# A change to a kernel

A Trainium2 kernel in raw Bass. Each change is traced through the code before it is run; then its result is given, and at the end why.

## The inputs

The reference program's inputs, by name, type and shape:

~~~text
x: float32 [6250, 256]
src: int32 [206250]
dst: int32 [206250]
L0_gnn_W: float32 [256, 256]
L0_gnn_att_src: float32 [4, 64]
L0_gnn_att_dst: float32 [4, 64]
L0_gnn_bias: float32 [256]
L0_ffn_ln_w: float32 [256]
L0_ffn_ln_b: float32 [256]
L0_ffn_W: float32 [256, 256]
L0_ffn_b: float32 [256]
~~~

## The kernel

This version passes the check below. Parts that the changes do not touch are left out, as marked.

~~~python
import itertools
import concourse.bass as bass
from concourse import mybir
from contextlib import ExitStack
F32 = mybir.dt.float32
I32 = mybir.dt.int32
I16 = mybir.dt.int16
U32 = mybir.dt.uint32
U16 = mybir.dt.uint16
BF16 = mybir.dt.bfloat16
ALU = mybir.AluOpType
ACT = mybir.ActivationFunctionType
AX = mybir.AxisListType
N, C, H, HID = 6250, 256, 4, 64
E_IN = 206250
P = 128
NT = -(-N // P)
NODES = P * NT
FULL = N // NT
REST = N - FULL * NT
assert FULL == P - 1
HR = HID + 1
SUMS = H * HR
ROW = SUMS + H
T = 13
STEPS = 124
CW = T * STEPS
EPAD = P * CW
E_LAST = E_IN - (P - 1) * CW
assert 0 < E_LAST <= CW
R = 4
TURNS = STEPS // R
assert TURNS * R == STEPS
L = T + 1
FLY = 6
LATE = STEPS - 5
SB = 403
NSB = EPAD // SB
assert NSB * SB == EPAD and NSB == 4 * P and CW == 4 * SB
NS = NT + 1
BATCH = [0, 2, 5, *range(10, NS + 1, 5)]
assert BATCH[-1] == NS
RL = 14
QT = 7
NQ = NT // QT
assert NQ * QT == NT
NEG = -1.0e30
SLOPE = 0.2
EPS = 1e-5
PAD_DST = 8191
ITERS = 30
CH = 2
NC = -(-NT // CH)
SHORT = NT - (NC - 1) * CH
assert CH == 2 and SHORT == 1
FT = [0, 4, 8, 14, 21, 28, 35, 42, NT]
NF = len(FT) - 1
FRONT = 3
JOIN = FT[FRONT] // CH
assert FT[FRONT] == CH * JOIN
OWN_ACT = [2, 2, 3]
assert all(b - a == QT for a, b in zip(FT[FRONT:], FT[FRONT + 1:]))
HS = 100.0
class Plan:
    def __init__(self, fetch, pace, below, share, norm, own, scale, step, mean, root, ready, every):
        n = QT
        self.at = dict(fetch=(fetch, pace, n), below=(below, 1, 1), share=(share, 1, 1), norm=(norm, 1, 1), own=(own, step, n),
                       scale=(scale, step, n), join=(scale + 1, step, n), both=(scale + 2, step, n),
                       spread=(scale + 3, step, n), mean=(mean, 1, 1), root=(root, 1, 1), ready=(ready, every, n))
# ... lines 70 to 76 stand in the diff
def due(q, stage):
    for b, plan in PLANS.items():
        first, every, count = plan.at[stage]
        i = q.n - first
        if 0 <= i < every * count and i % every == 0:
            return b, i // every
# ... lines 83 to 101 stand in the diff
        left[j] -= 1
        last[j] = q
    return made
ORDER = passes()
SEEN = {}
FORMER = []
for q, j in enumerate(ORDER):
    FORMER.append(SEEN.get(j))
    SEEN[j] = q
RT, RX, RV, G3 = 3, 5, 15, 3
assert RV % G3 == 0 and FAR0 % G3 == 0 and ALL % G3 == 0
FAR = [q >= FAR0 and q % 3 != 2 and j != NC - 1 for q, j in enumerate(ORDER)]
def tally(marks):
    return list(itertools.accumulate(int(m) for m in marks))
def ring_tally(marks, ring):
    seen, of = [0] * ring, []
    for q, m in enumerate(marks):
        seen[q % ring] += int(m)
        of.append(seen[q % ring])
    return of
NEARS = tally(not f for f in FAR)
FARS = tally(FAR)
SENT = ring_tally(FAR, RT)
TURNED = ring_tally(FAR, RX)
ROOTS = [q + 1 if q < FAR0 else FAR0 + (q - FAR0) // G3 + 1 for q in range(ALL)]
AHEAD, BEHIND = 3, 2
DONE = {q + BEHIND + 2: j for j, q in SEEN.items()}
FINISHED = {DONE[d]: n + 1 for n, d in enumerate(sorted(DONE))}
SPACED = 3
def stores():
    at, free = {}, 0
    for q, j in sorted((q, j) for j, q in SEEN.items()):
        step = q + BEHIND + 6
        if q < ALL - WIDE:
            step = max(step, free)
            free = step + SPACED
        at[step] = j
    assert len(at) == NC
    return at
STORES = stores()
class At:
    def __init__(self, n):
        self.n = n
        self.runs = 0 <= n < ALL
        if self.runs:
            self.j, self.far = ORDER[n], FAR[n]
            self.w = SHORT if self.j == NC - 1 else CH
            self.u, self.v, self.t, self.x = n % RX, n % RV, n % RT, NEARS[n] % 2
    def on(self, d):
        return At(self.n + d)
class Chain:
    def __init__(self, eng, sem):
        self.eng, self.sem, self.base, self.n, self.reg = eng, sem, 0, 0, 0
    def add(self, ins):
        self.n += 1
        return ins.then_inc(self.sem, 1)
    def mark(self):
        return self.base + self.n
    def wait(self, mark=None):
        self.eng.wait_ge(self.sem, self.reg + (self.mark() if mark is None else mark))
def turns(eng, count, body, chain=None, written=1):
    for i in range(written):
        start = chain.n if chain else 0
        body(i)
    if written == count:
        return
    if chain:
        per = chain.n - start
        chain.base, chain.n = chain.base + chain.n, 0
    with eng.Fori(written, count) as i:
        if chain:
            chain.reg = (i - written) * per
        body(i)
    if chain:
        assert chain.n == per
        chain.base, chain.n, chain.reg = chain.base + per * (count - written), 0, 0
def back(i, u, lag, ring):
    turns_back = (max(lag - u, 0) + ring - 1) // ring
    if isinstance(i, int) and i < turns_back:
        return None
    return i - turns_back, u - lag + turns_back * ring
def schedule(stages, ring):
    def body(i):
        for u in range(ring):
            for stage, lag in stages:
                at = back(i, u, lag, ring)
# ... lines 188 to 190 left out
def drain(stages, ring, steps):
    for extra in range(max(lag for _, lag in stages)):
        for stage, lag in stages:
            if lag > extra:
                k = steps + extra - lag
# ... lines 196 to 963 left out
def scan_ffn(nc, sem, res, dram, out, s_merged):
# ... lines 965 to 967 left out
    with ExitStack() as ctx:
# ... lines 969 to 972 left out
        th, h1, hs = (sb(n, [P, RT, CH * C]) for n in ("th", "h1", "hs"))
        h2, h2T = (sb(n, [P, RX, CH * C]) for n in ("h2", "h2T"))
        turned = nc.dram_tensor("turned", (RX, P, 2 * CH * C), U16).ap()
        apart = sb("apart", [P, 2, 2, QT, H])
# ... lines 977 to 980 left out
        cst = sb("cst", [P, RV, CH, 9])
        cmv = sb("cmv", [P, RV, CH, 2])
        rs = sb("rs", [P, RV, CH])
        nmean = sb("nmean", [P, NT])
        psum = ctx.enter_context(nc.psum_tensor("ps", [P, 8 * 512], F32))
        assert FT[1] * C == 2 * 512 == (FT[2] - FT[1]) * C and (FT[3] - FT[2]) * C == 3 * 512
# ... lines 987 to 1003 left out
        s_added = sem("s_added")
# ... lines 1005 to 1025 left out
        def chunk_rows(ap, j, w):
            return ap[:, j * CH:j * CH + w, :].rearrange("p a c -> p (a c)")
        def iterate(step, after):
            for q in range(ALL + after):
                step(At(q))
        def pieces(b):
            n = FT[b + 1] - FT[b]
            if b == FRONT - 1:
                return [(0, QT - n // 2, 0, n // 2), (1, QT - n // 2, n // 2, n)]
            return [(b % 2, 0, 0, n)]
        def tiles_before(b):
            return QT * (b - FRONT)
        def sync(sp):
            def own_rows(b):
                t0, t1 = FT[b:b + 2]
# ... lines 1041 to 1043 left out
                wait_count(sp, s_turned[q.u], 16 * (TURNED[q.n] - 1))
                sp.dma_start(turned[q.u, :, :], hs[:, q.t, :].bitcast(U16)).then_inc(s_sent[q.t], 16)
            def turn(q):
                sp.wait_ge(s_sent[q.t], 16 * SENT[q.n])
                wait_count(sp, s_prod, q.n + 1 - RX)
                sp.dma_start_transpose(h2T[:, q.u, :].bitcast(U16).rearrange("p (b n) -> p b n", n=2 * P),
                                       turned[q.u, :, :].rearrange("p (l c) -> (p l) c", l=2)).then_inc(s_turned[q.u], 16)
            parts = [0]
            def store(j):
                sp.wait_ge(s_fin, FINISHED[j])
                for p0, p1, t0, t1, rows in node_rows(out, j * CH, min((j + 1) * CH, NT)):
                    sp.dma_start(rows, X[p0:p1, t0:t1, :]).then_inc(s_out, 16)
                    parts[0] += 1
            sp.wait_ge(s_merged, 16)
            for b in range(FRONT + 2):
                if b == 2:
                    sp.wait_ge(s_scaled, 1)
                if b > 2:
                    sp.wait_ge(s_agg, b - 2)
                own_rows(b)
            def own_row(b, i):
                t = FT[b] + i
                sp.wait_ge(s_joined, tiles_before(b - 2) + i + 1)
                sp.dma_start(own[:, b % 2, i, :], haug.rearrange("(p i) c -> p i c", i=NT)[:, t, :]).then_inc(s_own[b], 16)
            loads = {}
            for b in range(FRONT + 2, NF):
                first, every, count = PLANS[b - 2].at["join"]
                for i in range(count):
                    loads[first + every * i + 4] = b, i
            def step(p):
                if p.runs and p.far:
                    send(p)
                q = p.on(-1)
                if q.runs and q.far:
                    turn(q)
                if p.n in loads:
                    own_row(*loads[p.n])
                if p.n in STORES:
                    store(STORES[p.n])
            iterate(step, BEHIND + 7)
            sp.wait_ge(s_out, 16 * parts[0])
        def gpsimd(pool):
            pool.wait_ge(s_merged, 16)
            ch = Chain(pool, s_pffn)
            g = nc.gpsimd
            def end_row(b, i):
                t = FT[b] + i
                wait_count(pool, s_S[t % FLY], 16 * (t // FLY))
                if i == 0 and FRONT <= b < FRONT + 2:
                    pool.wait_ge(s_scaled, FRONT)
                if i == 0 and b >= FRONT + 2:
                    pool.wait_ge(s_weighted, tiles_before(b - 1))
                n, slot, first, _ = next(piece for piece in pieces(b) if piece[2] <= i < piece[3])
                pool.indirect_dma_start(out=S[:, n, slot + i - first, :], out_offset=None, in_=sums[:, :],
                                        in_offset=bass.IndirectOffsetOnAxis(ap=end_idx[:, t:t + 1], axis=0),
                                        ).then_inc(s_S[t % FLY], 16)
            def roots(b):
                t0, t1 = FT[b:b + 2]
                pool.wait_ge(s_x1var, b + 1)
                ch.add(g.tensor_tensor(rstd[:, t0:t1], ve[:, t0:t1], half_neg[:, t0:t1], ALU.pow))
                ch.wait()
                g.tensor_tensor(nmr[:, t0:t1], rstd[:, t0:t1], nmean[:, t0:t1], ALU.mult).then_inc(s_x1root, 1)
            def own_tile(b, i):
                if i == 0:
                    pool.wait_ge(s_own[b], 16 if b < FRONT + 2 else 16 * QT)
                    pool.wait_ge(s_part, b + 1)
                o = own[:, b % 2, i, 0:SUMS].rearrange("p (h f) -> p h f", h=H)[:, :, 0:HID]
                g.tensor_tensor(o, o, part[:, b % 2, 1, i, :].unsqueeze(2).to_broadcast([P, H, HID]), ALU.mult).then_inc(s_ownt, 1)
            def add(q):
                pool.wait_ge(s_tanh, q.n + 1)
                wait_count(pool, s_silu, q.n + 1 - RT)
                pool.nop(nofuse=True)
                n = q.w * C
                g.tensor_tensor(h1[:, q.t, 0:n], chunk_rows(Hs, q.j, q.w), th[:, q.t, 0:n], ALU.add).then_inc(s_add, 1)
            def root(q, count):
                last = q.n + count - 1
                pool.wait_ge(s_ve, last + 1)
                wait_count(pool, s_aff, last + 1 - RV)
                of = slice(q.v, q.v + count)
                g.tensor_tensor(rs[:, of, :], cmv[:, of, :, 1], half_neg[:, 0:count * CH].rearrange("p (a c) -> p a c", c=CH),
# ... lines 1124 to 1132 stand in the diff
            root(At(0), 1)
# ... lines 1134 to 1145 stand in the diff
                if due(p, "root"):
                    roots(due(p, "root")[0])
                if p.runs:
                    add(p)
                if due(p, "own"):
                    own_tile(*due(p, "own"))
                q = p.on(-3)
                if 4 <= q.n < FAR0:
                    root(q, 1)
                if q.n >= FAR0 and q.n % G3 == G3 - 1:
                    root(q.on(1 - G3), G3)
            iterate(step, 3)
        def scalar(act):
            def shares(b):
                act.wait_ge(s_below, b + 1)
                n = FT[b + 1] - FT[b]
                nc.scalar.activation(share[:, b % 2, :, 0:n, :], apart[:, b % 2, :, 0:n, :], ACT.Tanh, scale=0.5).then_inc(s_share, 1)
            def own_tile(b, i):
                if i == 0:
                    act.wait_ge(s_own[b], 16)
                    act.wait_ge(s_part, b + 1)
                for h in range(H):
                    o = own[:, b % 2, i, h * HR:h * HR + HID]
                    last = nc.scalar.activation(o, o, ACT.Copy, scale=part[:, b % 2, 1, i, h:h + 1])
                return last
            def normalise(b, i):
                t = FT[b] + i
                if i == 0:
                    act.wait_ge(s_x1root, b + 1)
                last = nc.scalar.activation(Hs[:, t, :], X[:, t, :], ACT.Identity,
                                            scale=rstd[:, t:t + 1], bias=nmr[:, t:t + 1])
                if t % CH or t == NT - 1:
                    last.then_inc(s_norm, 1)
            def front_own(b):
# ... lines 1180 to 1187 stand in the diff
                act.wait_ge(s_add, q.n + 1)
                wait_count(act, s_ve, q.n + 1 - RX)
                if q.n >= RX:
                    before = q.n - RX
                    if FAR[before]:
                        act.wait_ge(s_split, FARS[before])
                    else:
                        act.wait_ge(s_xp, NEARS[before])
                nc.scalar.activation(h2[:, q.u, 0:n], h1[:, q.t, 0:n], ACT.Silu, scale=1.0 / HS).then_inc(s_silu, 1)
            def copy_t(q):
                n = q.w * C
                act.wait_ge(s_xp, NEARS[q.n])
                wait_count(act, s_prod, q.n + 1 - RX)
                nc.scalar.activation(h2T[:, q.u, 0:n], ps_x[q.x][:, 0:n], ACT.Copy).then_inc(s_h2T, 1)
            def split(q):
                act.wait_ge(s_silu, q.n + 1)
                wait_count(act, s_sent[q.t], 16 * (SENT[q.n] - 1))
                nc.scalar.activation(hs[:, q.t, :].bitcast(U16).rearrange("p (l c) -> p l c", l=2),
                                     h2[:, q.u, :].bitcast(U16).rearrange("p (c l) -> p l c", l=2), ACT.Copy).then_inc(s_split, 1)
            def tanh(q):
                n = q.w * C
                if FORMER[q.n] is None:
                    act.wait_ge(s_norm, q.j + 1)
                else:
                    act.wait_ge(s_aff, FORMER[q.n] + 1)
                wait_count(act, s_add, q.n + 1 - RT)
                act.nop(nofuse=True)
# ... lines 1215 to 1246 stand in the diff
                    tanh(p)
                q = p.on(-2)
# ... lines 1249 to 1258 stand in the diff
            dve.wait_ge(s_merged, 16)
            ch = Chain(dve, s_dffn)
            v = nc.vector
            ch.add(v.memset(cst[:, :, :, 6:8], 0.0))
            ch.add(v.memset(cst[:, :, :, 8:9], C * EPS))
            ch.wait()
            def shares(b):
                t0, t1 = FT[b:b + 2]
                i, n = b % 2, t1 - t0
                for q in range(FLY):
                    dve.wait_ge(s_S[q], 16 * ((t1 - q + FLY - 1) // FLY))
                for m, slot, i0, i1 in pieces(b):
                    gathered, alone = S[:, m, slot:slot + i1 - i0, SUMS:ROW], eself[:, t0 + i0:t0 + i1, :]
                    v.tensor_tensor(apart[:, i, 0, i0:i1, :], gathered, alone, ALU.subtract)
                    last = v.tensor_tensor(apart[:, i, 1, i0:i1, :], alone, gathered, ALU.subtract)
                last.then_inc(s_below, 1)
            def norms(b):
                i, n = b % 2, FT[b + 1] - FT[b]
                d = den[:, i, 0:n, :]
                dve.wait_ge(s_share, b + 1)
                ch.add(v.tensor_scalar(share[:, i, :, 0:n, :], share[:, i, :, 0:n, :], 1.0, None, ALU.add))
                ch.wait()
                for m, slot, i0, i1 in pieces(b):
                    ch.add(v.tensor_tensor(den[:, i, i0:i1, :], S[:, m, slot:slot + i1 - i0, HID:SUMS:HR], share[:, i, 0, i0:i1, :], ALU.mult))
                ch.wait()
                ch.add(v.tensor_tensor(d, d, share[:, i, 1, 0:n, :], ALU.add))
                ch.wait()
                ch.add(v.reciprocal(d, d))
                ch.wait()
                if b >= FRONT:
                    v.tensor_tensor(ps_part[:, i, :, :], share[:, i, 0, :, :], d, ALU.mult)
                    v.tensor_tensor(part[:, i, 1, :, :], share[:, i, 1, :, :], d, ALU.mult).then_inc(s_part, 1)
                    return
                v.tensor_tensor(part[:, i, :, 0:n, :], share[:, i, :, 0:n, :], d.unsqueeze(1).to_broadcast([P, 2, n, H]),
                                ALU.mult).then_inc(s_part, 1)
            def tile_heads(ap, width):
                return ap[:, :, 0:H * width].rearrange("p t (h f) -> p t h f", h=H)[:, :, :, 0:HID]
            def weighted(to, rows, b, a, i0, i1):
                return v.tensor_tensor(tile_heads(to, HID if a == 0 else HR), tile_heads(rows, HR),
                                       part[:, b % 2, a, i0:i1, :].unsqueeze(3).to_broadcast([P, i1 - i0, H, HID]), ALU.mult)
            def gathered(b):
                for m, slot, i0, i1 in pieces(b):
                    last = weighted(Hs[:, FT[b] + i0:FT[b] + i1, :], S[:, m, slot:slot + i1 - i0, :], b, 0, i0, i1)
                return last
            def gathered_tile(b, i):
                return v.tensor_tensor(ps_m.rearrange("p (h f) -> p h f", h=H), S[:, b % 2, i, 0:SUMS].rearrange("p (h f) -> p h f", h=H)[:, :, 0:HID],
                                       ps_part[:, b % 2, i, :].unsqueeze(2).to_broadcast([P, H, HID]), ALU.mult)
            def joined(b, i):
                to = ps_m.rearrange("p (h f) -> p h f", h=H)
                return v.tensor_tensor(to, to, own[:, b % 2, i, 0:SUMS].rearrange("p (h f) -> p h f", h=H)[:, :, 0:HID], ALU.add)
            def own_rows(b, i0, i1):
                o = own[:, b % 2, i0:i1, :]
                return weighted(o, o, b, 1, i0, i1)
            def added(b, i0, i1, agg):
                xs = X[:, FT[b] + i0:FT[b] + i1, :].rearrange("p t c -> p (t c)")
                return v.scalar_tensor_tensor(out=xs, in0=agg, scalar=0.0, in1=xs, op0=ALU.max, op1=ALU.add)
            def tile_joined(b, i):
                for h in range(H):
                    c = slice(h * HR, h * HR + HID)
                    last = v.scalar_tensor_tensor(out=Hs[:, FT[b] + i, h * HID:(h + 1) * HID], in0=S[:, b % 2, i, c],
                                                  scalar=part[:, b % 2, 0, i, h:h + 1], in1=own[:, b % 2, i, c],
                                                  op0=ALU.mult, op1=ALU.add)
                return last
            def spread(b, i):
                return v.bn_stats(bst[:, FT[b] + i, :], X[:, FT[b] + i, :])
            def means(b):
                t0, t1 = FT[b:b + 2]
                for t in range(t0, t1):
                    last = v.bn_aggr(mv[:, t, :], bst[:, t, :])
                ch.add(last)
                ch.wait()
                v.tensor_scalar(nmean[:, t0:t1], mv[:, t0:t1, 0], -1.0, None, ALU.mult)
                v.tensor_scalar(ve[:, t0:t1], mv[:, t0:t1, 1], EPS, 1.0 / (HS * HS), ALU.add, ALU.mult).then_inc(s_x1var, 1)
            def all_joined(b):
                n = FT[b + 1] - FT[b]
                dve.wait_ge(s_part, b + 1)
                dve.wait_ge(s_own[b], 16)
                ch.add(own_rows(b, OWN_ACT[b], n))
                ch.wait()
                for i in range(OWN_ACT[b], n):
# ... lines 1339 to 1343 left out
            def all_added(b):
                n = FT[b + 1] - FT[b]
                if b == 0:
                    dve.wait_ge(s_scaled, 1)
                    agg = Hs[:, FT[b]:FT[b + 1], :].rearrange("p t c -> p (t c)")
# ... lines 1349 to 1351 left out
                added(b, 0, n, agg).then_inc(s_added, 1)
                dve.wait_ge(s_added, b + 1)
                for i in range(n):
                    last = spread(b, i)
                ch.add(last)
                ch.wait()
                means(b)
            def all_weighted(b):
                n = FT[b + 1] - FT[b]
                dve.wait_ge(s_part, b + 1)
                ch.add(gathered(b))
                dve.wait_ge(s_own[b], 16)
                own_rows(b, OWN_ACT[b], n).then_inc(s_scaled, 1)
            at = {}
            def later_part(q):
                if due(q, "below"):
                    shares(due(q, "below")[0])
                if due(q, "norm"):
                    norms(due(q, "norm")[0])
                if due(q, "scale"):
                    b, i = due(q, "scale")
                    if i == 0:
                        dve.wait_ge(s_part, b + 1)
                    gathered_tile(b, i).then_inc(s_weighted, 1)
                if due(q, "join"):
                    b, i = due(q, "join")
                    n = tiles_before(b) + i
                    dve.wait_ge(s_weighted, n + 1)
                    dve.wait_ge(s_ownt, n + 1)
                    joined(b, i).then_inc(s_joined, 1)
                if due(q, "both"):
                    b, i = due(q, "both")
                    n = tiles_before(b) + i
                    dve.wait_ge(s_joined, n + 1)
                    added(b, i, i + 1, ps_m).then_inc(s_taken, 1)
                if due(q, "spread"):
                    b, i = due(q, "spread")
                    dve.wait_ge(s_taken, tiles_before(b) + i + 1)
                    ch.add(spread(b, i))
                    at[b, "spread"] = ch.mark()
                if due(q, "mean"):
                    b = due(q, "mean")[0]
                    ch.wait(at[b, "spread"])
                    means(b)
            def stats(q):
                dve.wait_ge(s_silu, q.n + 1)
                wait_count(dve, s_ve, q.n + 1 - RV)
                for a in range(q.w):
                    last = v.bn_stats(cst[:, q.v, a, 0:6], h2[:, q.u, a * C:(a + 1) * C])
                last.then_inc(s_bn, 1)
            def moments(q):
                dve.wait_ge(s_bn, q.n + 1)
                if q.n >= RV:
                    dve.wait_ge(s_r, ROOTS[q.n - RV])
                dve.nop(nofuse=True)
                for a in range(q.w):
                    last = v.bn_aggr(cmv[:, q.v, a, :], cst[:, q.v, a, :])
                last.then_inc(s_ve, 1)
            def affine(q, a):
                if a == 0:
                    dve.wait_ge(s_prod, q.n + 1)
                    dve.wait_ge(s_r, ROOTS[q.n])
                if a >= q.w:
                    return
                ins = v.scalar_tensor_tensor(out=Hs[:, q.j * CH + a, :], in0=ps_g[q.u][:, a * C:(a + 1) * C],
                                             scalar=rs[:, q.v, a:a + 1], in1=b100[:, :], op0=ALU.mult, op1=ALU.add)
                if a == q.w - 1:
                    ins.then_inc(s_aff, 1)
            def final(j):
                w = SHORT if j == NC - 1 else CH
                dve.wait_ge(s_aff, SEEN[j] + 1)
                v.scalar_tensor_tensor(out=chunk_rows(X, j, w), in0=chunk_rows(Hs, j, w), scalar=1.0 / HS,
                                       in1=chunk_rows(X, j, w), op0=ALU.mult, op1=ALU.add).then_inc(s_fin, 1)
            def spread_of(q):
                stats(q)
                moments(q)
            shares(0)
            norms(0)
            all_joined(0)
            shares(1)
            all_added(0)
            norms(1)
            all_weighted(1)
            shares(2)
# ... lines 1436 to 1452 stand in the diff
                    affine(lag, 0)
                if leads:
                    moments(lead)
                if lags:
                    affine(lag, 1)
                if p.n in DONE:
                    final(DONE[p.n])
            iterate(step, BEHIND + 2)
        def tensor(pe):
            def heads(ap, width):
                return ap[:, 0:H * width].rearrange("p (h f) -> p h f", h=H)[:, :, 0:HID]
            def add_own(b):
                pe.wait_ge(s_scaled, b + 1)
                pe.wait_ge(s_ownw, b + 1)
                for j in range(FT[b + 1] - FT[b]):
                    to = heads(ps_sum[b][:, j * C:(j + 1) * C], HID)
                    nc.tensor.matmul(to, ident[:, :], heads(Hs[:, FT[b] + j, :], HID), start=True, stop=False)
# ... lines 1470 to 1477 stand in the diff
                    last = nc.tensor.transpose(ps_x[q.x][:, n * P:(n + 1) * P], h2[:, q.u, n * P:(n + 1) * P], ident[:, :])
                last.then_inc(s_xp, 1)
            def product(q):
                if q.n in (1, 2):
                    pe.wait_ge(s_added, q.n + 1)
                if q.far:
                    pe.wait_ge(s_turned[q.u], 16 * TURNED[q.n])
                else:
                    pe.wait_ge(s_h2T, NEARS[q.n])
                wait_count(pe, s_aff, q.n + 1 - RX)
                for a in range(q.w):
                    for k in range(2):
                        last = nc.tensor.matmul(ps_g[q.u][:, a * C:(a + 1) * C], h2T[:, q.u, (a * 2 + k) * P:(a * 2 + k + 1) * P],
# ... lines 1491 to 1499 stand in the diff
            transposes(At(3))
# ... lines 1501 to 1509 stand in the diff
            iterate(step, 4)
        return sync, gpsimd, scalar, vector, tensor
def kernel(x, src, dst, L0_gnn_W, L0_gnn_att_src, L0_gnn_att_dst, L0_gnn_bias,
           L0_ffn_ln_w, L0_ffn_ln_b, L0_ffn_W, L0_ffn_b):
    import numpy as np
    import concourse.bacc as bacc
    from concourse.bass_utils import run_bass_kernel_spmd
    arrays = {
        "x": x, "src": src, "dst": dst, "gnn_W": L0_gnn_W, "att_src": L0_gnn_att_src,
        "att_dst": L0_gnn_att_dst, "gnn_bias": L0_gnn_bias, "ln_w": L0_ffn_ln_w, "ln_b": L0_ffn_ln_b,
        "ffn_W": L0_ffn_W, "ffn_b": L0_ffn_b,
    }
    arrays = {n: np.ascontiguousarray(a) for n, a in arrays.items()}
    arrays["src"] = arrays["src"].view(np.uint32)
    nc = bacc.Bacc("TRN2", target_bir_lowering=False, num_devices=1)
    args = [nc.dram_tensor(n, a.shape, mybir.dt.from_np(a.dtype), kind="ExternalInput").ap() for n, a in arrays.items()]
    out = nc.dram_tensor("out", (N, C), F32, kind="ExternalOutput").ap()
    build(nc, *args, out)
    return run_bass_kernel_spmd(nc, [arrays], core_ids=[0]).results[0]["out"]
~~~

## The check

Each version is built for the chip and then run in the instruction-level simulator with its race detector on. The run must end, and the outputs must be finite and agree with the reference within bounds. A version can fail by a data race, a semaphore race, a deadlock, NaN or inf, wrong values, a read of memory that it has not written, or a refusal by the build. The simulator fills memory that was never written with NaN and refuses most reads of bytes that still belong to an earlier tile.

## Change 1, to the kernel above

~~~diff
--- before.py
+++ after.py
@@ -70,7 +70,7 @@
     def last(self, stage):
         first, every, count = self.at[stage]
         return first + every * (count - 1)
-PLANS = {FRONT: Plan(5, 1, 10, 17, 15, 22, 19, 3, 43, 48, 50, 1)}
+PLANS = {FRONT: Plan(6, 1, 11, 18, 16, 23, 20, 3, 43, 48, 50, 1)}
 for b in range(FRONT + 1, NF):
     q = 24 + 80 * (b - FRONT - 1)
     PLANS[b] = Plan(q, 8, q + 54, q + 62, q + 63, q + 70, q + 70, 11, q + 141, q + 148, q + 151, 3)
@@ -83,19 +83,21 @@
     return None
 def ready_at(j):
     t = min(CH * j + CH, NT) - 1
+    if t < FT[FRONT - 1]:
+        return 0
     if t < FT[FRONT]:
-        return 0
+        return THIRD
     b = (t - FT[FRONT]) // QT + FRONT
     first, every, _ = PLANS[b].at["ready"]
     return first + every * (t - FT[b]) + 1
 ALL = ITERS * NC
 FAR0, EARLY = 54, 60
-APART, WIDE = JOIN, 10
+ROUND, APART, WIDE, THIRD = FT[FRONT - 1] // CH, JOIN, 10, 6
 FAVOUR = 8
 def passes():
     left, last, made = [ITERS] * NC, [-ALL] * NC, []
     for q in range(ALL):
-        apart = APART if q < EARLY else WIDE
+        apart = ROUND if q < THIRD else APART if q < EARLY else WIDE
         free = [j for j in range(NC) if left[j] and ready_at(j) <= q and q - last[j] >= apart]
         j = max(free, key=lambda j: (left[j] - FAVOUR * (j < WIDE), -last[j], -j))
         made.append(j)
@@ -1124,9 +1126,8 @@
                                 ALU.pow).then_inc(s_r, 1)
             for b in range(FRONT):
                 for i in range(FT[b + 1] - FT[b]):
-                    if (b, i) == (2, 5):
-                        roots(0)
                     end_row(b, i)
+            roots(0)
             add(At(0))
             add(At(1))
             roots(1)
@@ -1134,12 +1135,13 @@
             root(At(1), 1)
             add(At(2))
             add(At(3))
+            add(At(4))
             roots(2)
             root(At(2), 1)
             root(At(3), 1)
-            add(At(4))
+            add(At(5))
             def step(p):
-                if p.n < 5:
+                if p.n < 6:
                     return
                 if due(p, "fetch"):
                     end_row(*due(p, "fetch"))
@@ -1180,8 +1182,8 @@
                 for i in range(OWN_ACT[b]):
                     last = own_tile(b, i)
                 last.then_inc(s_ownw, 1)
-            def front_rows(b):
-                for i in range(FT[b + 1] - FT[b]):
+            def front_rows(b, chunk):
+                for i in range(CH * chunk, CH * (chunk + 1)):
                     normalise(b, i)
             def silu(q):
                 n = q.w * C
@@ -1215,32 +1217,38 @@
                 nc.scalar.activation(th[:, q.t, 0:n], chunk_rows(Hs, q.j, q.w), ACT.Tanh, scale=1.0 / HS).then_inc(s_tanh, 1)
             act.wait_ge(s_merged, 16)
             nc.scalar.activation(spare[:, :], half_neg[:, 0:1], ACT.Silu)
-            for b in range(2):
-                shares(b)
-                front_own(b)
-            front_rows(0)
+            shares(0)
+            front_own(0)
+            shares(1)
+            front_own(1)
+            front_rows(0, 0)
             tanh(At(0))
+            shares(2)
+            front_rows(0, 1)
             tanh(At(1))
-            shares(2)
             silu(At(0))
             silu(At(1))
             front_own(2)
-            front_rows(1)
-            tanh(At(2))
-            tanh(At(3))
             copy_t(At(0))
             copy_t(At(1))
+            front_rows(1, 0)
+            tanh(At(2))
+            front_rows(1, 1)
+            tanh(At(3))
+            tanh(At(4))
             silu(At(2))
             silu(At(3))
             copy_t(At(2))
             copy_t(At(3))
-            front_rows(2)
-            tanh(At(4))
+            tanh(At(5))
+            silu(At(4))
             def step(p):
-                if p.n < 5:
+                if p.n <= 5:
                     return
                 if due(p, "share"):
                     shares(due(p, "share")[0])
+                if THIRD <= p.n < THIRD + JOIN - ROUND:
+                    front_rows(FRONT - 1, p.n - THIRD)
                 if due(p, "ready"):
                     normalise(*due(p, "ready"))
                 if p.runs:
@@ -1249,10 +1257,10 @@
                 if q.runs and q.far:
                     split(q)
                 q = p.on(-1)
-                if q.runs:
+                if q.n > 4 and q.runs:
                     silu(q)
                 q = p.on(-3)
-                if 4 <= q.n < ALL and not q.far:
+                if 3 < q.n < ALL and not q.far:
                     copy_t(q)
             iterate(step, 3)
         def vector(dve):
@@ -1436,17 +1444,21 @@
             norms(2)
             all_weighted(2)
             all_added(1)
-            for q in range(2):
-                spread_of(At(q))
+            spread_of(At(0))
+            spread_of(At(1))
             all_added(2)
-            for q in range(2, 4):
-                spread_of(At(q))
+            for a in range(CH):
+                affine(At(0), a)
+            for a in range(CH):
+                affine(At(1), a)
+            spread_of(At(2))
+            spread_of(At(3))
             def step(p):
                 lead = p.on(AHEAD)
                 later_part(p)
-                leads = 4 <= lead.n < ALL
+                leads = 3 < lead.n < ALL
                 lag = p if p.n < FAR0 else p.on(-BEHIND)
-                lags = p.n < FAR0 or FAR0 <= lag.n < ALL
+                lags = 1 < p.n < FAR0 or FAR0 <= lag.n < ALL
                 if leads:
                     stats(lead)
                 if lags:
@@ -1470,8 +1482,6 @@
                     last = nc.tensor.matmul(to, ident[:, :], heads(own[:, b % 2, j, :], HR), start=False, stop=True)
                 last.then_inc(s_agg, 1)
             def transposes(q):
-                if q.n == 0:
-                    pe.wait_ge(s_added, 1)
                 pe.wait_ge(s_silu, q.n + 1)
                 wait_count(pe, s_h2T, NEARS[q.n] - 2)
                 for n in range(q.w * 2):
@@ -1491,9 +1501,9 @@
                                                 WT[:, k, :], start=(k == 0), stop=(k == 1))
                 last.then_inc(s_prod, 1)
             add_own(1)
-            add_own(2)
             transposes(At(0))
             transposes(At(1))
+            add_own(2)
             product(At(0))
             product(At(1))
             transposes(At(2))
@@ -1501,9 +1511,9 @@
             product(At(2))
             product(At(3))
             def step(p):
-                if 4 <= p.n < ALL and not p.far:
+                if 3 < p.n < ALL and not p.far:
                     transposes(p)
-                if 4 + 2 <= p.n < FAR0 + 2:
+                if 3 + 2 < p.n < FAR0 + 2:
                     product(p.on(-2))
                 if p.n >= FAR0 + 4:
                     product(p.on(-4))
~~~

### Trace

1. Hunks in order.
- PLANS[3] early stages move one step later: fetch 6, below 11, share 18, norm 16, own 23, scale 20.
- `ready_at` and `passes`: chunks 0-3 ready at 0, chunks 4-6 at THIRD=6, spacing ROUND=4 before step 6.
- Pool: `roots(0)` follows all front `end_row`s; `add(At(4))` precedes `roots(2)`; `add(At(5))` joins the prologue; the step skips p<6.
- ACT: `front_rows(b, chunk)` goes by chunk; shares(2), copy_t(0), copy_t(1), tanh(4), tanh(5) and silu(4) move; the third group is normalised in steps 6-8.
- DVE: affine(0), affine(1) follow `all_added(2)`; the loop's affines start at 2.
- PE: the `s_added` wait in `transposes` goes; `add_own(2)` follows transposes(0), (1). PSUM views ps_x, ps_g, ps_sum.

2. ORDER by hand. q=0..3 gives chunks 0,1,2,3. At q=4 only chunk 0 has 4-0>=4; at q=5 chunk 1. At q=6,7,8 chunks 4,5,6 have the most left. q=9: chunk 2, 9-2=7. q=10: 3; q=11: 0 (last 4); q=12: 1 (last 5); q=13: 4. The cycle of seven closes, with no empty `free`.

3. Does the move to WIDE at q=60 find candidates? Chunks 7,8,9 become ready at 52,54,56. By hand: 52→7, 53→3, 54→8, 55→4, 56→9, 57→5, 58→6, 59→7. At 60 chunks 0 (46) and 1 (47) qualify: 60→0, 61→1, 62→2, 63→3, 64→8, 65→4, 66→9, 67→5, 68→6, 69→7, 70→0. Spacing 10 holds. The far end of the list is not walked.

4. s_norm. `normalise` increments on odd t. front_rows(0,0) gives 1, (0,1) gives 2, (1,0) t=4,5 gives 3, (1,1) gives 4. `THIRD <= p.n < THIRD + JOIN - ROUND` is 6,7,8, tiles 8..13, counts 5,6,7. tanh(6), chunk 4, waits 5, issued just before it. tanh(4) is chunk 0 with FORMER 0 and waits s_aff 1; tanh(5) waits 2.

5. Prologue deadlock? Pool `roots(0)` waits s_x1var 1; DVE `all_added(0)` needs shares(1), whose gathers Pool has issued already. ACT shares(2) follows tanh(0) and waits s_below 3; tanh(0) needs only roots(0), so DVE reaches shares(2). norms(2) gets s_share 3. ACT front_own(2) waits s_part 3 from norms(2), before `all_added(1)`. PE add_own(1), transposes(0), (1) need silu(0), (1), issued before front_own(2). add_own(2) then has s_scaled 3 and s_ownw 3.

6. Continuing: ACT copy_t(0), (1) have s_xp 1,2. front_rows(1,0) waits s_x1root 2: DVE all_added(1) needs s_agg 1, which PE gave first. DVE spread_of(0), (1) need silu 2. all_added(2) needs add_own(2). affine(0) needs s_prod 1 and s_r 1: product(0) has s_h2T 1, and Pool root(0) follows roots(1). ACT tanh(4) gets s_aff 1. silu(2) needs s_add 3 from add(2), which waits tanh(2) only. DVE spread_of(2) comes after the affines, so tanh(4) before silu(2) makes no circle.

7. Rings of three. tanh(4) waits s_add 2, tanh(5) waits 3. add(4) waits `s_silu` 2, add(5) waits 3. silu(4) needs s_add 5; add(4) precedes roots(2) on Pool. root(2), root(3) need s_ve 3,4 from silu(2), (3). All are issued earlier in ACT's order.

8. First loop trips. DVE p=1: stats(4), silu 5 is in the prologue. p=2: stats(5) needs silu 6, ACT p=6: tanh(6), then silu(5), with add(5) in Pool's prologue. Then affine(2). ACT p=9, tanh(9), chunk 2, waits s_aff 3: DVE p=2. Copies: at p=6 q.n=3 is excluded, p=7 gives copy_t(4). PE product(4) runs at p=6. Affines are 0,1 before the loop and 2.. within it, none twice. silu(5) is at p=6, so none is missed.

9. Shifted plan. DVE below at 11 waits for the Pool fetch at 12. Pool reaches 12 with tanh(11), which needs s_aff 5 (DVE 4), and root(8), which needs s_ve 9 (DVE 5). DVE norm at 16 waits for ACT share at 18: ACT 17 needs aff 11 (DVE 10), silu(16) needs s_ve 12 (DVE 8). DVE join at 21 waits for Pool's own tile at 23: tanh(23) needs aff 17 (DVE 16), root(19) needs s_ve 20 (DVE 16). The last spread is 23+18=41, before mean 43. None circles.

10. Is the removed `s_added` wait needed? silu(0) needs add(0), tanh(0), s_norm 1, s_x1root 1, s_x1var 1, and `means(0)` comes after `dve.wait_ge(s_added, 1)`. The edge remains through that chain.

11. Moving add_own(2) behind transposes: can ps_x share banks with ps_sum[2]? In the passing version transposes(0) was not ordered after DVE's read in all_added(2), since spread_of(0), (1) ran ahead of it, and its result would have been overlaid on unread sums. They must be apart. The same argument parts ps_x from ps_sum[1], because only s_added 1 was implied there.

12. Product(0) and ps_sum[1]. Formerly copy_t(0) stood behind `front_rows(1)`, so s_h2T 1 implied s_x1var 2 and the read of ps_sum[1] was over. Now copy_t(0) comes before it, and add_own(2) waits only for s_scaled 3, which DVE gives before all_added(1). Product(0) may therefore write ps_g[0] while DVE reads ps_sum[1]. A shared bank would be a fault; the Trainium skill's PSUM page says two engines on the same bank and quadrant collide.

13. The view definitions are left out. What the printed lines show: `if q.n in (1, 2): pe.wait_ge(s_added, q.n + 1)` guards product 1 against group 1 and product 2 against group 2, and leaves product 0 bare. The group sizes 2+2+3 use seven of eight banks, and one bank is free of sums. ps_x on group 0's banks, ps_g[0] on the free bank, ps_g[1] and the ps_m bank in group 1, and ps_g[2..4] in group 2 fit these waits exactly. Had ps_g[0] lain in group 1, the wait would belong at 0. This is an inference and stays the open risk.

14. affine(0) overwrites Hs chunk 0 after s_prod 1, which follows add(0) and tanh(0). `part` slot 0 is rewritten by norms(2) behind s_share 3, and ACT issues shares(2) after front_own(0) on a strict FIFO queue. `own` loads for b=3,4 still wait s_agg 1,2. S slots for b=2 start at 4, behind b=0's four tiles in one half and b=1's four in the other.

15. Weighing: no deadlock, lost increment or stale read appears. The riskiest new access is product(0)'s write into ps_g[0] beside all_added(1); the line closing it is the wait at `q.n in (1, 2)`, read with the bank count. The forecast is a pass, with a PSUM race as the alternative.

Verdict before the run: it passes the check (chance of passing: 76 in 100).

### Result

The version passed the check.

## Why change 1 passed

A near version deadlocked:

~~~text
DeadlockException: Deadlock detected!
simulate(): machine quiescent with 7 timeline(s) still parked — deadlock:
  Core 0: PL waits for an instruction of its own.
  Core 0: PL is stuck at I-10593 (RegisterMove, just before kernel.py:1099): s_S2 (Sem211) is 32 and must be >= 48. PL I-10594 (DMACopy, kernel.py:1099) would add 16, but comes 1 instruction after this wait, on the same engine; 4 more instructions would add to it.
  Core 0: PE is stuck at I-41167 (EventSemaphore, just before kernel.py:1488): s_silu (Sem232) is 11 and must be >= 12. ACT I-17025 (Activation, kernel.py:1198) would add 1, but comes 1 instruction after I-17024, where ACT is stuck; 738 more instructions would add to it.
[cut]
~~~

From that version to this one:

~~~diff
--- before.py
+++ after.py
@@ -71,5 +71,5 @@
         first, every, count = self.at[stage]
         return first + every * (count - 1)
-PLANS = {FRONT: Plan(5, 1, 10, 17, 15, 22, 19, 3, 43, 48, 50, 1)}
+PLANS = {FRONT: Plan(6, 1, 11, 18, 16, 23, 20, 3, 43, 48, 50, 1)}
 for b in range(FRONT + 1, NF):
     q = 24 + 80 * (b - FRONT - 1)
~~~

The likeliest break was the meeting of two edits. The Pool step now begins `if p.n < 6: return`, and group 3's tiles are fetched by `due(p, "fetch")` inside that same step. With `Plan(6, 1, 11, ...)` the seven fetches fall at steps 6 to 12. The guard skips none, so `end_row(3, 0)`, tile 14, is issued.

The near version differs only in keeping `Plan(5, 1, 10, ...)`. Its fetch for step 5 was swallowed by the guard, so tile 14 was never fetched. Tile 14 belongs to `s_S[14 % 6]`, ring 2. Tiles 2 and 8 raise it to 32. Tile 20, fetched at step 11, waits for `16 * (t // FLY)` = 48. The message shows exactly this: `s_S2` "is 32 and must be >= 48", on Pool itself. It also counts I-10594 plus "4 more", five remaining increments where tiles 14, 20, 26, 32, 38 and 44 would be six. Pool stops before `add(11)`, so `silu(11)` lacks `s_add` 12 and PE waits for `s_silu` 12.

The parent kernel paired guard 5 with fetch 5. The deciding rule comes from the code: a scheduled stage must not fall on a step that returns early. The semaphore values come from the message.

On a chip. No chip run of this version is shown, and a pass in the simulator leaves that open.

The trace in hindsight. The forecast was right, but no step decided it. Step 1 lists "fetch 6" and "the step skips p<6" without joining them, and step 9 tests only the last fetch, at 12.
Step 12, "add_own(2) waits only for s_scaled 3": it also waits for `s_ownw` 3, which ACT gives after `s_part` 3 and which does not depend on `all_added(1)` either.
Step 13, "use seven of eight banks": `add_own` is called for groups 1 and 2 only, and group 0 takes its sums from `Hs`, so the printed sums fill 2 + 3 = 5.
Step 13's bank layout is a guess over left-out lines, and step 11 infers placement too. The pass settles step 12's doubt for the simulator only.

To carry over. When a prologue absorbs another step and the loop's early return moves from 5 to 6, check that every stage scheduled inside that loop, here the Pool fetch, has its first step at or after the new guard.
